# A change to a kernel

A Trainium2 kernel in raw Bass. Each change is traced through the code before it is run; then its result is given, and at the end why.

## The inputs

The reference program's inputs, by name, type and shape:

~~~text
x: float32 [8, 256, 256]
ctx_2048: float32 [8, 64, 256]
itok_Sx4_0_63: int32 [256, 4]
L0_xattn_desc_router: float32 [64, 256]
L0_xattn_W_q: float32 [256, 256]
L0_xattn_b_q: float32 [256]
L0_ffn_router_w: float32 [16, 256]
L0_ffn_e_bias: float32 [16]
L0_ffn_gate_up_proj: float32 [16, 192, 256]
L0_ffn_down_proj: float32 [16, 256, 96]
L0_ffn_shared_gate_w: float32 [96, 256]
L0_ffn_shared_up_w: float32 [96, 256]
L0_ffn_shared_down_w: float32 [256, 96]
L1_xattn_context_lens: int32 [1]
L1_xattn_Wq: float32 [256, 256]
L1_xattn_bq: float32 [256]
L1_xattn_gq: float32 [256]
L1_xattn_Wk: float32 [256, 256]
L1_xattn_bk: float32 [256]
L1_xattn_gk: float32 [256]
L1_xattn_Wv: float32 [256, 256]
L1_xattn_bv: float32 [256]
L1_xattn_Wk_img: float32 [256, 256]
L1_xattn_bk_img: float32 [256]
L1_xattn_gk_img: float32 [256]
L1_xattn_Wv_img: float32 [256, 256]
L1_xattn_bv_img: float32 [256]
L1_xattn_Wo: float32 [256, 256]
L1_xattn_bo: float32 [256]
L1_ffn_w_gate: float32 [8, 256]
L1_ffn_w1: float32 [8, 704, 256]
L1_ffn_w2: float32 [8, 256, 704]
L1_ffn_w3: float32 [8, 704, 256]
~~~

## The kernel

This version passes the check below. Parts that the changes do not touch are left out, as marked.

~~~python
import math
from contextlib import ExitStack
import numpy as np
import concourse.bass as bass
from concourse import mybir
F32 = mybir.dt.float32
BF16 = mybir.dt.bfloat16
I32 = mybir.dt.int32
ALU = mybir.AluOpType
ACT = mybir.ActivationFunctionType
AX = mybir.AxisListType
P = 128
B, S, D = 8, 256, 256
KD = D // P
NT = B * S // P
TB = S // P
NK = 64
TOPK_SETS = 4
E0, I0 = 16, 96
C0 = E0 * I0 // P + 1
E1, I1 = 8, 704
C1 = -(-I1 // P)
H, HD = 16, 16
NEG = -3.0e38
FOUND = 3.0e38
ROUND = 12582912.0
Q_IN = 128
Q_OUT = 65536.0
HALF1 = I1 // 2
W13 = 2 * I1
# ... lines 31 to 37 stand in the diff
    return [float(v) for v in c.convert(kind=np.polynomial.Polynomial).coef]
def program(nc, x_in, ctx_in, ctxT_in, itok_in, descT_in, wq0_in, bq0_in, rw0_in, ebias_in,
            gu0_in, dn0_in, wq1_in, bq1_in, gq1_in, wk1_in, bk1_in, gk1_in, wv1_in, bv1_in,
            wo1_in, bo1_in, wg1_in, wexp_in, out_rows):
    with ExitStack() as st:
        def sb(name, shape, dt=F32):
            return st.enter_context(nc.sbuf_tensor(name, shape, dt))
# ... lines 45 to 51 stand in the diff
            v = tensor[:, first:first + int(np.prod(shape))]
            names = "abcd"[:len(shape)]
            if len(shape) > 1:
                v = v.rearrange(f"p ({' '.join(names)}) -> p {' '.join(names)}",
# ... lines 56 to 62 stand in the diff
        kvar = view(wexp, 4096, B * NK // P)
        krst = view(wexp, 4100, B * NK // P)
        kdiag = view(wexp, 4608, B * NK // P, P)
# ... lines 66 to 74 left out
        negmask = view(wexp, 13568, TB, NK)
        hit = view(wexp, 13696, TB, NK)
# ... lines 77 to 81 left out
        sg0 = view(wexp, late + KD * GU0 + C0 * D, 2, 512)
        hm0 = view(wexp, late + KD * GU0 + C0 * D + 1024, 2, 512)
        h0 = view(wexp, late + KD * GU0 + C0 * D + 2048, 2, 512)
# ... lines 85 to 90 stand in the diff
        spread = arena[0:96, 1792:2560].bitcast(BF16)
        sc0 = view(arena, 2560, NT, E0)
        sel0 = view(arena, 2816, NT, E0 + 4)
# ... lines 94 to 96 left out
        shift = view(arena, 0, H * NK)
        probs = view(arena, 1024, H * NK)
        sqT = view(arena, 2048, 2, KD, S)
# ... lines 100 to 106 stand in the diff
        zz = view(arena, 1408, NT, E1)
        po = view(arena, 1536, NT, E1)
        keep = view(arena, 1664, NT, E1)
        slot = view(arena, 1792, NT, E1)
        cum = view(arena, 1920, 2, NT, E1)
        xt1 = view(arena, 0, 2, KD, P)
# ... lines 113 to 120 stand in the diff
        st6 = sb("st6", [P, TB, 6])
        mv = sb("mv", [P, TB, 2])
        mean = sb("mean", [P, NT])
        carrier = sb("carrier", [P, 1])
        ve = sb("ve", [P, NT])
        rstd = sb("rstd", [P, NT])
        mhalf = sb("mhalf", [P, 1])
        m8 = sb("m8", [P, NT, 8])
        t8 = sb("t8", [P, NT, 8])
# ... lines 130 to 143 stand in the diff
        kT = sb("kT", [P, KD, B * NK])
        vbd = sb("vbd", [P, B, H // 2, 2 * (HD + 1)])
# ... lines 146 to 148 left out
        rec1 = sb("rec1", [P, H])
        ssq = sb("ssq", [P, NT])
# ... lines 151 to 164 stand in the diff
            return ps[:, 512 * i:512 * (i + n)]
        a_exp, a_masked, a_max, a_mixed = sem("a_exp"), sem("a_masked"), sem("a_max"), sem("a_mixed")
        a_picked, a_rec, a_route, a_routed = sem("a_picked"), sem("a_rec"), sem("a_route"), sem("a_routed")
        a_scored, a_top, a_turned, a_wT = sem("a_scored"), sem("a_top"), sem("a_turned"), sem("a_wT")
        a_wts = sem("a_wts")
        b_c3, b_cT, b_down, b_hidden = sem("b_c3"), sem("b_cT"), sem("b_down"), sem("b_hidden")
        b_logits, b_max, b_prod, b_sig = sem("b_logits"), sem("b_max"), sem("b_prod"), sem("b_sig")
# ... lines 172 to 192 stand in the diff
        ln_stats, ln_turned, ln_var = sem("ln_stats"), sem("ln_turned"), sem("ln_var")
        pool_fill, pool_slot, pool_step = sem("pool_fill"), sem("pool_slot"), sem("pool_step")
# ... lines 195 to 202 stand in the diff
        def each(eng, n, lead, step, body):
            for i in range(lead):
                body(i, i)
            with eng.Fori(0, (n - lead) // step) as turn:
                for j in range(step):
                    body(turn * step + (lead + j), lead + j)
        block = st.enter_context(nc.Block())
        @block.sync
        def _(sp):
            x_v = x_in.rearrange("b (j p) d -> p (b j) d", p=P)
            half = NT // 2
            rows_v = out_rows.rearrange("(t p) d -> p t d", p=P)
# ... lines 215 to 221 left out
            for k in range(KD):
                for m, src in enumerate((wk1_in, wv1_in)):
                    sp.dma_start(wkv[:, k, m, :], src[k * P:(k + 1) * P, :]).then_inc(in_kv, 16)
                for r in range(2):
                    sp.dma_start(ctxT[:, k, :, r, :], ctxT_in[k * P:(k + 1) * P, :].rearrange(
                        "p (b n) -> p b n", b=B)).then_inc(in_kv, 16)
            for m, src in enumerate((bq1_in, gq1_in, bk1_in, gk1_in)):
                sp.dma_start(vecs[:, m, :], src).then_inc(in_kv, 16)
            sp.dma_start(bv_row, bv1_in.unsqueeze(0)).then_inc(in_kv, 16)
            sp.dma_start(rw0[:, :, :], rw0_in.rearrange("(k p) n -> p k n", p=P)).then_inc(in_rest, 16)
            sp.dma_start(ebias[:, :], ebias_in.partition_broadcast(P)).then_inc(in_rest, 16)
# ... lines 233 to 267 stand in the diff
            pool.memset(ident[:, :], 0.0).then_inc(pool_step, 1)
# ... lines 269 to 275 stand in the diff
                               base=0, pattern=[[-1, P]], channel_multiplier=1).then_inc(pool_step, 1)
            pool.affine_select(out=hmask[:, :], in_=hmask[:, :], compare_op=ALU.is_ge, fill=0.0,
                               base=0, pattern=[[-HD, H // 2]], channel_multiplier=1).then_inc(pool_step, 1)
            pool.wait_ge(pool_step, 7)
            pool.affine_select(out=hmask[:, :], in_=hmask[:, :], compare_op=ALU.is_ge, fill=0.0,
# ... lines 281 to 290 stand in the diff
            pool.wait_ge(pool_slot, 1)
            pool.affine_select(out=upper[:, :], in_=upper[:, :], compare_op=ALU.is_ge, fill=0.0,
                               base=-1, pattern=[[1, P]], channel_multiplier=-1).then_inc(pool_slot, 1)
# ... lines 294 to 302 left out
            pool.tensor_tensor(krst, kvar, mhalf[:, 0:1].broadcast_to([P, B * NK // P]), ALU.pow).then_inc(k_pow, 1)
# ... lines 304 to 306 left out
            for part in range(3):
                pool.wait_ge(pool_step, 10 + part)
# ... lines 309 to 316 stand in the diff
                for m in range(KD):
                    pool.tensor_tensor(
                        kbd[:, k % 2, m * 512:(m + 1) * 512].rearrange("p (h n) -> p h n", h=H // 2),
                        kT[:, m:m + 1, bass.ds(b * NK, NK)].broadcast_to([P, H // 2, NK]),
                        hmask[:, :].unsqueeze(2).broadcast_to([P, H // 2, NK]),
# ... lines 322 to 351 stand in the diff
                def one(b, k):
                    act.wait_ge(ln_turned, norm * B + b + 1)
                    act.activation(xnT[:, :, bass.ds(b * S, S)],
# ... lines 355 to 383 left out
            def silu_group(g, k):
                for c in range(C0):
# ... lines 386 to 388 left out
                        act.wait_ge(b_prod, i if c == 0 else i - 1)
# ... lines 390 to 396 stand in the diff
                    act.wait_ge(c_ssq, b - 1)
                for m in range(KD):
                    act.activation(sqT[:, k % 2, m, :], bank(2 + k % 2)[:, m * S:(m + 1) * S], ACT.Square,
                                   bias=vecs[:, 0, m:m + 1]).then_inc(c_sq, 1)
                    act.activation(xnT[:, m, bass.ds(b * S, S)], bank(2 + k % 2)[:, m * S:(m + 1) * S],
                                   ACT.Identity, bias=vecs[:, 0, m:m + 1]).then_inc(c_qT, 1)
# ... lines 403 to 414 left out
            def copy_probs(t, k):
                act.wait_ge(c_turned, t + 1)
                if k >= 2:
                    act.wait_ge(c_pv, t - 1)
                act.activation(pT[:, k % 2, :, :], bank(2, 2).rearrange("p (c n) -> p c n", c=8),
                               ACT.Copy).then_inc(c_pT, 1)
            def copy_att(t, k):
                act.wait_ge(c_attT, t + 1)
# ... lines 423 to 432 stand in the diff
            pick_tile(0, 0)
# ... lines 434 to 444 stand in the diff
                               scale=rstd[:, bass.ds(t, 1)]).then_inc(xr_rows, 1)
            def copy_slot_rows(i, k):
                act.wait_ge(d_xturned, i + 1)
# ... lines 448 to 466 left out
        def _(pe):
# ... lines 468 to 531 left out
            for b in range(B):
                pe.wait_ge(a_wT, b // 2 + 1)
                if b >= 2:
                    pe.wait_ge(x_new, TB * (b - 1))
                for j in range(TB):
                    t = b * TB + j
                    mm = pe.matmul(bank(6 + b % 2)[:, j * D:(j + 1) * D], wT[:, t * P:(t + 1) * P], ctx_sb[:, b, :],
# ... lines 539 to 545 stand in the diff
                for k in range(KD):
# ... lines 547 to 549 left out
            pe.wait_ge(in_ffn0, 48)
# ... lines 551 to 570 left out
            def ffn0_group(g, k):
                if k:
                    up0(g, 0, k)
                    down0(g - 1, C0 - 1, k)
                for c in range(C0 - 1):
                    if k or c >= 2:
                        pe.wait_ge(b_hidden, g * C0 + c - 1)
                    pe.matmul(bank(4 + c % 2), spread[:, c * P:(c + 1) * P], cT[:, bass.ds(g * 512, 512)],
                              start=True, stop=True).then_inc(b_spread, 1)
                    up0(g, c + 1, k)
                    down0(g, c, k)
# ... lines 582 to 605 left out
            def squares(b, k):
                pe.wait_ge(c_sq, b * KD + KD)
                for j in range(TB):
                    for m in range(KD):
                        mm = pe.matmul(bank(7)[:, bass.ds(b * TB + j, 1)], sqT[:, k % 2, m, j * P:(j + 1) * P],
                                       ones[:, 0:1], start=(m == 0), stop=(m == KD - 1))
                mm.then_inc(c_ssq, 1)
            def queries_squares(b, k):
# ... lines 614 to 620 stand in the diff
                pe.wait_ge(c_qt, t + 1)
                if k % TB == 0:
                    pe.wait_ge(c_kbd, t + KD)
                if k:
                    pe.wait_ge(c_shift, t)
# ... lines 626 to 644 left out
            def turn_att(t, k):
                pe.wait_ge(c_att, t + 1)
                if k:
                    pe.wait_ge(c_attTc, t)
                for m in range(KD):
                    mm = pe.transpose(bank(5)[:, m * P:(m + 1) * P], att[:, m * P:(m + 1) * P], ident[:, :])
                mm.then_inc(c_attT, 1)
            def project(t, k):
                pe.wait_ge(c_attTc, t + 1)
# ... lines 654 to 682 stand in the diff
            for t in range(NT):
                if t % TB == 0:
                    pe.wait_ge(ln_copied, 3 * B + t // TB + 1)
                for h in range(KD):
# ... lines 687 to 697 stand in the diff
                    pe.wait_ge(d_xt, i)
                for h in range(KD):
                    mm = pe.transpose(bank(7)[:, h * P:(h + 1) * P], xg[:, k % 2, h * P:(h + 1) * P], ident[:, :])
                mm.then_inc(d_xturned, 1)
# ... lines 702 to 732 left out
            def block_pe(i, k, more=True):
# ... lines 734 to 736 left out
                if more:
                    turn_slots(i + 1, k + 1)
# ... lines 739 to 747 stand in the diff
        @block.vector
        def _(dve):
            def stats(norm, b):
                dve.memset(carrier[:, :], 0.0)
                for j in range(TB):
                    dve.bn_stats(st6[:, j, :], x_sb[:, b * TB + j, :]).then_inc(ln_stats, 1)
                dve.wait_ge(ln_stats, (norm * B + b) * TB + TB)
                dve.memset(carrier[:, :], 0.0)
                for j in range(TB):
                    dve.bn_aggr(mv[:, j, :], st6[:, j, :]).then_inc(ln_mv, 1)
                dve.wait_ge(ln_mv, (norm * B + b) * TB + TB)
                dve.tensor_copy(mean[:, bass.ds(b * TB, TB)], mv[:, :, 0])
                dve.tensor_scalar(ve[:, bass.ds(b * TB, TB)], mv[:, :, 1], 1e-5, None,
                                  ALU.add).then_inc(ln_var, 1)
# ... lines 762 to 780 left out
            dve.wait_ge(in_x1, 16)
# ... lines 782 to 784 left out
            dve.wait_ge(in_itok, 16)
            dve.wait_ge(pool_step, 9)
# ... lines 787 to 799 stand in the diff
            dve.wait_ge(s_mask, 2 + TB * TOPK_SETS)
            def pick(b, k):
                dve.wait_ge(a_scored, 4 * (b // 4 + 1))
                pair = bass.ds(b * TB, TB)
                dve.tensor_tensor(ms[:, pair, :], bank(2, 2).rearrange("p (t n) -> p t n", t=NT)[:, pair, :],
                                  negmask, ALU.add).then_inc(a_masked, 1)
# ... lines 806 to 847 left out
            def mix_sets(b, k):
                dve.wait_ge(a_mixed, b + 1)
                for j in range(TB):
                    t = b * TB + j
                    dve.scalar_tensor_tensor(out=x_sb[:, t, :], in0=bank(6 + k % 2)[:, j * D:(j + 1) * D],
                                             scalar=recs[:, bass.ds(t, 1)], in1=x_sb[:, t, :],
                                             op0=ALU.mult, op1=ALU.add).then_inc(x_new, 1)
                dve.wait_ge(x_new, b * TB + TB)
                stats(1, b)
# ... lines 857 to 863 stand in the diff
            dve.memset(arena[:, 1024:1792], 0.0).then_inc(b_step, 1)
            dve.wait_ge(b_sig, 1)
            dve.tensor_tensor(sel0[:, :, 0:E0], sc0, ebias[:, :].unsqueeze(1).broadcast_to([P, NT, E0]),
                              ALU.add).then_inc(b_step, 1)
# ... lines 868 to 889 left out
            dve.tensor_tensor(res0, cw0, c3[:, :, 0:E0], ALU.subtract).then_inc(b_step, 1)
            dve.wait_ge(b_step, 10)
# ... lines 892 to 898 stand in the diff
                    dve.tensor_tensor(hm0[0:rows_, c % 2, :], sg0[0:rows_, c % 2, :], bank(2 + c % 2)[0:rows_, :],
                                      ALU.mult).then_inc(b_prod, 1)
                    if k or c >= 2:
                        dve.wait_ge(b_down, i if c == 0 else i - 1)
                    dve.wait_ge(b_prod, i + 1)
                    if c < C0 - 1:
                        dve.wait_ge(b_spread, g * (C0 - 1) + c + 1)
# ... lines 906 to 924 stand in the diff
            def centre(t, k):
                dve.wait_ge(c_scores, t + 1)
                s = bank(0, 2).rearrange("p (h n) -> p h n", h=H)
                dve.tensor_reduce(mx1[:, :], s, AX.X, ALU.max).then_inc(c_max, 1)
                dve.wait_ge(c_max, t + 1)
# ... lines 930 to 933 left out
            def divide(t, k):
# ... lines 935 to 938 left out
                if k:
                    dve.wait_ge(c_attT, t)
                dve.tensor_tensor(att.rearrange("p (h n) -> p h n", h=H), v[:, :, 0:HD],
                                  rec1[:, :].unsqueeze(2).broadcast_to([P, H, HD]), ALU.mult).then_inc(c_att, 1)
            def add_att(t, k):
                dve.wait_ge(c_proj, t + 1)
# ... lines 945 to 964 stand in the diff
            rows(3)
            done = [0]
            def step(instruction):
                instruction.then_inc(d_step, 1)
                done[0] += 1
# ... lines 970 to 987 stand in the diff
            dve.wait_ge(d_max, NT)
            dve.tensor_tensor(keep, key, over_experts(m8[:, :, 1]), ALU.is_ge).then_inc(kept, 1)
            dve.wait_ge(kept, 1)
# ... lines 991 to 1021 left out
            step(dve.tensor_tensor(nb, upto, nb, ALU.subtract))
            step(dve.tensor_scalar(nb, nb, float(P), 1.0, ALU.mult, ALU.add))
            step(dve.tensor_tensor(slot, slot, nb.unsqueeze(1).broadcast_to([P, NT, E1]), ALU.add))
# ... lines 1025 to 1061 stand in the diff
                if k:
                    dve.wait_ge(d_turned, i)
                dve.tensor_tensor(h1.rearrange("p (a n) -> p a n", a=2),
                                  sg1.rearrange("p (a n) -> p a n", a=2),
                                  bank(2, 2).rearrange("p (a n) -> p a n", a=2)[:, :, 0:HALF1],
# ... lines 1067 to 1076 stand in the diff
    g = {name: np.asarray(a) for name, a in inputs.items()}
    gu, dn = g["L0_ffn_gate_up_proj"], g["L0_ffn_down_proj"]
# ... lines 1079 to 1087 left out
    wexp = np.zeros((P, E1, WE), w1.dtype)
# ... lines 1089 to 1112 left out
    args.append(nc.dram_tensor("out_rows", ((NT + 1) * P, D), F32, kind="ExternalOutput").ap())
    program(nc, *args)
    return _run(nc, [feed], core_ids=[0]).results[0]["out_rows"][0:NT * P].reshape(B, S, D)
~~~

## The check

Each version is built for the chip and then run in the instruction-level simulator with its race detector on. The run must end, and the outputs must be finite and agree with the reference within bounds. A version can fail by a data race, a semaphore race, a deadlock, NaN or inf, wrong values, a read of memory that it has not written, or a refusal by the build. The simulator fills memory that was never written with NaN and refuses most reads of bytes that still belong to an earlier tile.

## Change 1, to the kernel above

~~~diff
--- before.py
+++ after.py
@@ -31,7 +31,8 @@
 WE = KD * W13 + C1 * D
 TOP1 = 2
 NBLK = (TOP1 * NT * P - E1) // P + E1
-XW = D + 4
+NSRC = TOP1 * NT
+RING = 8
 def exp_coefficients(degree=8):
     z = np.linspace(-1, 0, 4001)
     c = np.polynomial.chebyshev.Chebyshev.fit(z, np.exp(z), degree, domain=[-1, 0])
@@ -45,7 +46,7 @@
         def sem(name):
             return st.enter_context(nc.semaphore(name))
         x_sb = sb("x_sb", [P, NT, D])
-        xmem = sb("xmem", [P, NT * XW])
+        xmem = sb("xmem", [P, NT * D])
         wexp = sb("wexp", [P, E1 * WE])
         arena = sb("arena", [P, 4224])
         def view(tensor, first, *shape):
@@ -56,7 +57,7 @@
                                 **dict(zip(names[:-1], shape)))
             return v
         xnT = view(xmem, 0, KD, NT * P)
-        xr = view(xmem, 0, NT, XW)
+        xr = view(xmem, 0, NT, D)
         ctxT = view(wexp, 0, KD, B, 2, NK)
         wkv = view(wexp, 2048, KD, 2, D)
         ksq = view(wexp, 3072, KD, B * NK)
@@ -85,6 +86,7 @@
         last = 7 * WE
         kbd = view(wexp, last, 2, 1024)
         pT = view(wexp, last + 2048, 2, 8, P)
+        bo_rows = view(wexp, last + 4096, D)
         xn = view(arena, 0, 2, TB, D)
         cT = arena[0:96, 0:1024].bitcast(BF16)
         c3 = arena[:, 1024:1792].bitcast(BF16).rearrange("p (t c) -> p t c", t=NT)
@@ -100,7 +102,7 @@
         qt = view(arena, 3072, 2, KD, P)
         att = view(arena, 3584, D)
         attT = view(arena, 3840, KD, P)
-        filler = view(arena, 1024, XW)
+        filler = view(arena, 1024, D)
         li = view(arena, 1024, NT, E1)
         sh = view(arena, 1152, NT, E1)
         key = view(arena, 1280, NT, E1)
@@ -113,8 +115,10 @@
         sg1 = view(arena, 512, I1)
         h1 = view(arena, 1216, I1)
         hT = view(arena, 2176, C1, P)
-        xg = view(arena, 2944, 2, XW)
-        yb = view(arena, 3464, 2, D)
+        xg = view(arena, 2944, 2, D)
+        yb = view(arena, 3456, 2, D)
+        onehot = view(arena, 2176, RING, P)
+        placed = view(arena, 3200, RING, 2 * NBLK)
         ident = sb("ident", [P, P])
         identb = sb("identb", [P, P], BF16)
         ones = sb("ones", [P, P])
@@ -130,14 +134,13 @@
         negm = sb("negm", [P, NT])
         sums = sb("sums", [P, NT])
         recs = sb("recs", [P, NT])
-        iota64 = sb("iota64", [P, NK])
+        iota = sb("iota", [P, P])
         itok = sb("itok", [P, TB, TOPK_SETS], I32)
         bq0 = sb("bq0", [P, KD])
         rw0 = sb("rw0", [P, KD, E0])
         ebias = sb("ebias", [P, E0])
         wq1 = sb("wq1", [P, KD, D])
         wo1 = sb("wo1", [P, KD, D])
-        bo_row = sb("bo_row", [1, D])
         vecs = sb("vecs", [P, 4, KD])
         gg = sb("gg", [P, KD])
         wg1 = sb("wg1", [P, KD, E1])
@@ -151,14 +154,19 @@
         rq = sb("rq", [P, NT])
         nmr = sb("nmr", [P, NT])
         small8 = sb("small8", [P, 3, E1])
-        slot_i = sb("slot_i", [P, 2, NT], I32)
+        place = sb("place", [P, 2, NT])
+        column = sb("column", [P, 2, NT])
+        inblock = sb("inblock", [P, 2, NT])
+        rowval = sb("rowval", [P, 2, NT])
+        weight = sb("weight", [P, 2, NT])
         upper = sb("upper", [P, P])
-        slotno = sb("slotno", [P, NBLK])
+        token = sb("token", [P, NT])
+        norow = sb("norow", [P, 1])
+        slot_w = sb("slot_w", [P, NBLK])
+        slot_row = sb("slot_row", [P, NBLK], I32)
         blkno = sb("blkno", [P, NBLK])
         blk = sb("blk", [P, NBLK])
         blk_i = sb("blk_i", [P, NBLK], I32)
-        wb = sb("wb", [P, 2])
-        row_i = sb("row_i", [P, 2], I32)
         m1 = sb("m1", [P, NT])
         ps = st.enter_context(nc.psum_tensor("ps", [P, 8 * 512], F32))
         def bank(i, n=1):
@@ -172,21 +180,22 @@
         b_silu, b_spread, b_step, b_turned = sem("b_silu"), sem("b_spread"), sem("b_step"), sem("b_turned")
         b_up = sem("b_up")
         blk_ready, counted, fill_done, gg_ready = sem("blk_ready"), sem("counted"), sem("fill_done"), sem("gg_ready")
-        kept, logits_done, res_done, rest_done = sem("kept"), sem("logits_done"), sem("res_done"), sem("rest_done")
-        scattered, slot_ready = sem("scattered"), sem("slot_ready")
-        c_att, c_attT, c_attTc, c_kbd = sem("c_att"), sem("c_attT"), sem("c_attTc"), sem("c_kbd")
-        c_max, c_pT, c_probs, c_proj = sem("c_max"), sem("c_pT"), sem("c_probs"), sem("c_proj")
-        c_pv, c_q, c_qT, c_qt = sem("c_pv"), sem("c_q"), sem("c_qT"), sem("c_qt")
-        c_rec, c_rq, c_scores, c_shift = sem("c_rec"), sem("c_rq"), sem("c_scores"), sem("c_shift")
-        c_sq, c_ssq, c_turned, c_var = sem("c_sq"), sem("c_ssq"), sem("c_turned"), sem("c_var")
+        kept, res_done, rest_done, slots_known = sem("kept"), sem("res_done"), sem("rest_done"), sem("slots_known")
+        xn_stored = sem("xn_stored")
+        c_att, c_attT, c_attTc, c_biased = sem("c_att"), sem("c_attT"), sem("c_attTc"), sem("c_biased")
+        c_kbd, c_max, c_pT, c_probs = sem("c_kbd"), sem("c_max"), sem("c_pT"), sem("c_probs")
+        c_proj, c_pv, c_q, c_qT = sem("c_proj"), sem("c_pv"), sem("c_q"), sem("c_qT")
+        c_qt, c_rec, c_rq, c_scores = sem("c_qt"), sem("c_rec"), sem("c_rq"), sem("c_scores")
+        c_shift, c_sq, c_ssq, c_turned = sem("c_shift"), sem("c_sq"), sem("c_ssq"), sem("c_turned")
+        c_var = sem("c_var")
         d_added, d_down, d_hT, d_hidden = sem("d_added"), sem("d_down"), sem("d_hT"), sem("d_hidden")
-        d_logits, d_max, d_silu, d_step = sem("d_logits"), sem("d_max"), sem("d_silu"), sem("d_step")
-        d_turned, d_up, d_weight, d_wstep = sem("d_turned"), sem("d_up"), sem("d_weight"), sem("d_wstep")
+        d_logits, d_max, d_onehot, d_placed = sem("d_logits"), sem("d_max"), sem("d_onehot"), sem("d_placed")
+        d_silu, d_step, d_turned, d_up = sem("d_silu"), sem("d_step"), sem("d_turned"), sem("d_up")
         d_xt, d_xturned, d_y = sem("d_xt"), sem("d_xturned"), sem("d_y")
         dve_const = sem("dve_const")
-        in_ctx, in_exp0, in_exp7, in_ffn0 = sem("in_ctx"), sem("in_exp0"), sem("in_exp7"), sem("in_ffn0")
-        in_itok, in_kv, in_rest, in_set0 = sem("in_itok"), sem("in_kv"), sem("in_rest"), sem("in_set0")
-        in_x0, in_x1 = sem("in_x0"), sem("in_x1")
+        in_bo, in_ctx, in_exp0, in_exp7 = sem("in_bo"), sem("in_ctx"), sem("in_exp0"), sem("in_exp7")
+        in_ffn0, in_itok, in_kv, in_rest = sem("in_ffn0"), sem("in_itok"), sem("in_kv"), sem("in_rest")
+        in_set0, in_x0, in_x1 = sem("in_set0"), sem("in_x0"), sem("in_x1")
         k_copied, k_diag, k_pow, k_psum = sem("k_copied"), sem("k_diag"), sem("k_pow"), sem("k_psum")
         k_scaled, k_spread, k_sum, k_var = sem("k_scaled"), sem("k_spread"), sem("k_sum"), sem("k_var")
         ln_copied, ln_mv, ln_rows, ln_rstd = sem("ln_copied"), sem("ln_mv"), sem("ln_rows"), sem("ln_rstd")
@@ -195,8 +204,8 @@
         s_mask = sem("s_mask")
         v_psum, v_ready = sem("v_psum"), sem("v_ready")
         x_new = sem("x_new")
-        xr_extra, xr_id, xr_rows, xr_shift = sem("xr_extra"), sem("xr_id"), sem("xr_rows"), sem("xr_shift")
-        slots_x = nc.dram_tensor("slots_x", (NBLK, P, XW), F32, kind="Internal").ap()
+        xr_rows, xr_shift = sem("xr_rows"), sem("xr_shift")
+        xn_rows = nc.dram_tensor("xn_rows", ((NT + 1) * P, D), F32, kind="Internal").ap()
         xg_in = [sem("xg_in0"), sem("xg_in1")]
         XA, XB, XC = NT, NT + NT // 2, 2 * NT + NT // 2
         NG = NT // 4
@@ -233,35 +242,31 @@
             for k in range(KD):
                 sp.dma_start(gu0[:, k, :], gu0_in[k * P:(k + 1) * P, :]).then_inc(in_ffn0, 16)
             sp.dma_start(dn0, dn0_in).then_inc(in_ffn0, 16)
-            sp.dma_start(bo_row[:, :], bo1_in.unsqueeze(0)).then_inc(in_rest, 16)
             sp.dma_start(wq1[:, :, :], wq1_in.rearrange("(k p) n -> p k n", p=P)).then_inc(in_rest, 16)
             sp.dma_start(wo1[:, :, :], wo1_in.rearrange("(k p) n -> p k n", p=P)).then_inc(in_rest, 16)
             sp.dma_start(wg1[:, :, :], wg1_in.rearrange("(k p) n -> p k n", p=P)).then_inc(in_rest, 16)
-            sp.wait_ge(pool_fill, 2)
-            sp.dma_start(slots_x.rearrange("b p n -> p b n"),
-                         filler.unsqueeze(1).broadcast_to([P, NBLK, XW])).then_inc(fill_done, 16)
-            sp.dma_start(rows_v[:, NT, :], filler[:, 0:D]).then_inc(rest_done, 16)
+            xn_v = xn_rows.rearrange("(t p) d -> p t d", p=P)
+            sp.wait_ge(pool_fill, 1)
+            sp.dma_start(xn_v[:, NT, :], filler).then_inc(fill_done, 16)
+            sp.dma_start(rows_v[:, NT, :], filler).then_inc(rest_done, 16)
             sp.wait_ge(x_new, XA)
             sp.wait_ge(v_ready, 2 * B)
             for e in range(5):
                 sp.dma_start(wexp[:, e * WE:(e + 1) * WE], wexp_in[:, e, :]).then_inc(in_exp0, 16)
             sp.wait_ge(b_down, 4 * C0)
+            sp.dma_start(bo_rows, bo1_in.partition_broadcast(P)).then_inc(in_bo, 16)
             for e in range(5, 7):
                 sp.dma_start(wexp[:, e * WE:(e + 1) * WE], wexp_in[:, e, :]).then_inc(in_exp0, 16)
             sp.wait_ge(x_new, XC)
             sp.dma_start(wexp[:, last:last + WE], wexp_in[:, 7, :]).then_inc(in_exp7, 16)
             sp.dma_start(rows_v[:, 0:NT, :], x_sb[:, :, :]).then_inc(res_done, 16)
-            def load_slots(i, k):
-                if k >= 2:
-                    sp.wait_ge(d_weight, (i - 1) * 2)
-                    sp.wait_ge(d_xturned, i - 1)
-                sp.dma_start(xg[:, k % 2, :], slots_x[i, :, :]).then_inc(xg_in[k % 2], 16)
-            sp.wait_ge(scattered, 16 * 2 * NT)
-            each(sp, NBLK - 1, 2, 2, load_slots)
-            load_slots(NBLK - 1, 2)
+            for q in range(NT // 4):
+                sp.wait_ge(xr_rows, 4 * (q + 1))
+                sp.dma_start(xn_v[:, 4 * q:4 * (q + 1), :], xr[:, 4 * q:4 * (q + 1), :]).then_inc(xn_stored, 16)
             sp.wait_ge(rest_done, 16)
             sp.wait_ge(fill_done, 16)
             sp.wait_ge(res_done, 16)
+            sp.wait_ge(xn_stored, 16 * NT // 4)
             sp.wait_ge(d_added, 16 * NBLK)
         @block.gpsimd
         def _(pool):
@@ -269,7 +274,7 @@
             pool.memset(ones[:, :], 1.0).then_inc(pool_step, 1)
             pool.memset(hmask[:, :], 1.0).then_inc(pool_step, 1)
             pool.memset(mhalf[:, :], -0.5).then_inc(pool_step, 1)
-            pool.iota(iota64[:, :], [[1, NK]], base=0, channel_multiplier=0,
+            pool.iota(iota[:, :], [[1, P]], base=0, channel_multiplier=0,
                       allow_small_or_imprecise_dtypes=True).then_inc(pool_step, 1)
             pool.wait_ge(pool_step, 5)
             pool.affine_select(out=ident[:, :], in_=ident[:, :], compare_op=ALU.not_equal, fill=1.0,
@@ -281,10 +286,10 @@
                                base=HD - 1, pattern=[[HD, H // 2]], channel_multiplier=-1).then_inc(pool_step, 1)
             pool.tensor_copy(identb[:, :], ident[:, :]).then_inc(pool_step, 1)
             pool.memset(filler, 0.0).then_inc(pool_fill, 1)
-            pool.wait_ge(pool_fill, 1)
-            pool.iota(filler[:, D:D + 1].bitcast(I32), [[0, 1]], base=NT * P, channel_multiplier=1).then_inc(pool_fill, 1)
             pool.memset(upper[:, :], 1.0).then_inc(pool_slot, 1)
-            pool.iota(slotno[:, :], [[P, NBLK]], base=0, channel_multiplier=1,
+            pool.iota(token[:, :], [[P, NT]], base=-NT * P, channel_multiplier=1,
+                      allow_small_or_imprecise_dtypes=True).then_inc(pool_slot, 1)
+            pool.iota(norow[:, :], [[0, 1]], base=NT * P, channel_multiplier=1,
                       allow_small_or_imprecise_dtypes=True).then_inc(pool_slot, 1)
             pool.iota(blkno[:, :], [[1, NBLK]], base=0, channel_multiplier=0,
                       allow_small_or_imprecise_dtypes=True).then_inc(pool_slot, 1)
@@ -309,8 +314,6 @@
                 pool.affine_select(out=v, in_=v, compare_op=ALU.not_equal, fill=1.0, base=-32 * part,
                                    pattern=[[-1, E0], [0, I0]], channel_multiplier=1).then_inc(pool_step, 1)
             power(2)
-            pool.wait_ge(c_var, 1)
-            pool.tensor_tensor(rq[:, :], ssq[:, :], mhalf[:, 0:1].broadcast_to([P, NT]), ALU.pow).then_inc(c_rq, 1)
             def diagonal(b, k):
                 if k >= 2:
                     pool.wait_ge(c_scores, (b - 1) * TB)
@@ -322,30 +325,44 @@
                         ALU.mult).then_inc(c_kbd, 1)
             pool.wait_ge(x_new, XB)
             pool.wait_ge(k_scaled, KD)
-            each(pool, B, 2, 2, diagonal)
+            for b in range(2):
+                diagonal(b, b)
+            pool.wait_ge(in_bo, 16)
+            def add_bias(b, k):
+                pool.wait_ge(ln_rows, 2 * B + b + 1)
+                o = x_sb[:, bass.ds(b * TB, TB), :]
+                pool.tensor_tensor(o, o, bo_rows.unsqueeze(1).broadcast_to([P, TB, D]), ALU.add).then_inc(c_biased, 1)
+            each(pool, B, 0, 2, add_bias)
+            pool.wait_ge(c_var, 1)
+            pool.tensor_tensor(rq[:, :], ssq[:, :], mhalf[:, 0:1].broadcast_to([P, NT]), ALU.pow).then_inc(c_rq, 1)
+            with pool.Fori(1, B // 2) as pair:
+                for k in range(2):
+                    diagonal(pair * 2 + k, 2 + k)
             power(3)
-            pool.wait_ge(logits_done, 1)
-            pool.iota(xr[:, :, D].bitcast(I32), [[P, NT]], base=0, channel_multiplier=1).then_inc(xr_id, 1)
-            pool.wait_ge(fill_done, 16)
-            pool.wait_ge(slot_ready, 2)
-            pool.wait_ge(xr_extra, 3)
-            pool.wait_ge(xr_id, 1)
-            for t in range(NT):
-                pool.wait_ge(xr_rows, t + 1)
-                for w in range(2):
-                    pool.indirect_dma_start(
-                        out=slots_x.rearrange("b p n -> (b p) n"),
-                        out_offset=bass.IndirectOffsetOnAxis(ap=slot_i[:, w, t:t + 1], axis=0),
-                        in_=xr[:, t, :], in_offset=None).then_inc(scattered, 16)
-            pool.wait_ge(res_done, 16)
-            pool.wait_ge(rest_done, 16)
-            for i in range(NBLK):
+            def fetch(i):
+                if i >= 2:
+                    pool.wait_ge(d_xturned, i - 1)
+                pool.indirect_dma_start(
+                    out=xg[:, i % 2, :], out_offset=None, in_=xn_rows,
+                    in_offset=bass.IndirectOffsetOnAxis(ap=slot_row[:, i:i + 1], axis=0)).then_inc(xg_in[i % 2], 16)
+            def add_rows(i):
                 pool.wait_ge(d_y, i + 1)
                 if i:
                     pool.wait_ge(d_added, 16 * i)
                 pool.indirect_dma_start(
-                    out=out_rows, out_offset=bass.IndirectOffsetOnAxis(ap=row_i[:, i % 2:i % 2 + 1], axis=0),
+                    out=out_rows, out_offset=bass.IndirectOffsetOnAxis(ap=slot_row[:, i:i + 1], axis=0),
                     in_=yb[:, i % 2, :], in_offset=None, compute_op=ALU.add).then_inc(d_added, 16)
+            pool.wait_ge(fill_done, 16)
+            pool.wait_ge(xn_stored, 16 * NT // 4)
+            pool.wait_ge(slots_known, 2)
+            for i in range(4):
+                fetch(i)
+            pool.wait_ge(res_done, 16)
+            pool.wait_ge(rest_done, 16)
+            for i in range(NBLK):
+                add_rows(i)
+                if i + 4 < NBLK:
+                    fetch(i + 4)
         @block.scalar
         def _(act):
             def copy_rows(norm):
@@ -390,7 +407,7 @@
                     act.activation(sg0[0:rows, c % 2, :], bank(c % 2)[0:rows, :], ACT.Silu).then_inc(b_silu, 1)
             each(act, NG, 1, 1, silu_group)
             copy_rows(2)
-            act.wait_ge(in_rest, 16 * 6)
+            act.wait_ge(in_rest, 16 * 5)
             def queries(b, k):
                 act.wait_ge(c_q, b + 1)
                 if k >= 2:
@@ -423,10 +440,10 @@
                 act.activation(attT, bank(5)[:, 0:D].rearrange("p (k n) -> p k n", k=KD), ACT.Copy).then_inc(c_attTc, 1)
             act.wait_ge(c_qT, B * KD)
             def softmax_tile(t, k, more=True):
+                if k >= 2:
+                    copy_att(t - 2, k - 2)
                 if k >= 1:
                     copy_probs(t - 1, k - 1)
-                if k >= 2:
-                    copy_att(t - 2, k - 2)
                 if more:
                     pick_tile(t + 1, k + 1)
                 exp_scores(t, k)
@@ -434,11 +451,11 @@
             each(act, NT - 4, 4, 4, softmax_tile)
             for t in range(NT - 4, NT):
                 softmax_tile(t, 4 + t % 4, t < NT - 1)
+            copy_att(NT - 2, 2)
             copy_probs(NT - 1, 3)
-            copy_att(NT - 2, 2)
             copy_att(NT - 1, 3)
             copy_rows(3)
-            act.wait_ge(logits_done, 1)
+            act.wait_ge(d_logits, 1)
             act.wait_ge(xr_shift, 1)
             with act.Fori(0, NT) as t:
                 act.activation(xr[:, t, 0:D], x_sb[:, t, :], ACT.Identity, bias=nmr[:, bass.ds(t, 1)],
@@ -539,7 +556,7 @@
                                    start=True, stop=True)
                 mm.then_inc(a_mixed, 1)
             turn_rows(1)
-            pe.wait_ge(in_rest, 16 * 6)
+            pe.wait_ge(in_rest, 16 * 5)
             for t in range(NT):
                 if t % TB == 0:
                     pe.wait_ge(ln_copied, B + t // TB + 1)
@@ -614,7 +631,7 @@
                 queries(b, k)
                 if k >= 1:
                     squares(b - 1, k - 1)
-            pe.wait_ge(in_rest, 16 * 6)
+            pe.wait_ge(in_rest, 16 * 5)
             each(pe, B, 2, 2, queries_squares)
             squares(B - 1, 1)
             def scores(t, k):
@@ -654,29 +671,29 @@
                 if k:
                     pe.wait_ge(x_new, t + XB)
                 for m in range(KD):
-                    pe.matmul(bank(6)[:, 0:D], attT[:, m, :], wo1[:, m, :], start=(m == 0), stop=False)
-                pe.matmul(bank(6)[:, 0:D], ones[0:1, :], bo_row[:, :], start=False, stop=True).then_inc(c_proj, 1)
+                    mm = pe.matmul(bank(6)[:, 0:D], attT[:, m, :], wo1[:, m, :], start=(m == 0), stop=(m == KD - 1))
+                mm.then_inc(c_proj, 1)
             def attend(t, k, base=None, at_tile=0):
                 b0 = 0 if base is None else base
                 if k < NT:
                     scores(t, k)
+                if k >= 2:
+                    turn_att(t - 2, k - 2)
                 if k >= 1:
                     turn_probs(t - 1, k - 1)
                 if k >= 2:
-                    turn_att(t - 2, k - 2)
+                    project(t - 2, k - 2)
                 if k >= 1:
                     values(t - 1, k - 1, b0 + (at_tile - 1) // TB)
-                if k >= 2:
-                    project(t - 2, k - 2)
             for t in range(4):
                 attend(t, t, 0, t)
             with pe.Fori(0, B // 2 - 1) as pair:
                 for j in range(4):
                     attend(pair * 4 + (4 + j), 4 + j, pair * 2 + 2, j)
+            turn_att(NT - 2, 2)
             turn_probs(NT - 1, 3)
-            turn_att(NT - 2, 2)
+            project(NT - 2, 2)
             values(NT - 1, 3, B - 1)
-            project(NT - 2, 2)
             turn_att(NT - 1, 3)
             project(NT - 1, 3)
             turn_rows(3)
@@ -687,11 +704,18 @@
                     mm = pe.matmul(bank(6)[:, t * E1:(t + 1) * E1], xnT[:, h, t * P:(t + 1) * P], wg1[:, h, :],
                                    start=(h == 0), stop=(h == KD - 1))
             mm.then_inc(d_logits, 1)
-            pe.wait_ge(pool_slot, 4)
+            pe.wait_ge(pool_slot, 5)
             pe.wait_ge(kept, 1)
             pe.matmul(bank(4)[:, 0:NT * E1], upper[:, :], keep.rearrange("p t e -> p (t e)"), start=True, stop=True)
             pe.matmul(bank(5)[:, 0:NT * E1], ones[:, :], keep.rearrange("p t e -> p (t e)"),
                       start=True, stop=True).then_inc(counted, 1)
+            def spread_slots(n, k, last_one=False):
+                pe.wait_ge(d_onehot, n + 1)
+                pe.matmul(bank(6)[:, 0:2 * NBLK], onehot[:, k % RING, :], placed[:, k % RING, :],
+                          start=(k == 0), stop=last_one).then_inc(d_placed, 1)
+            each(pe, NSRC - RING, RING, RING, spread_slots)
+            for n in range(NSRC - RING, NSRC):
+                spread_slots(n, n, n == NSRC - 1)
             def turn_slots(i, k):
                 pe.wait_ge(xg_in[k % 2], ((i // 2) * 16 if isinstance(i, int) else (i - k % 2) * 8) + 16)
                 if k:
@@ -739,9 +763,8 @@
                 turn_hidden(i, k)
             pe.wait_ge(in_exp0, 16 * 7)
             pe.wait_ge(in_exp7, 16)
+            turn_slots(0, 0)
             pe.wait_ge(blk_ready, 1)
-            pe.wait_ge(slot_ready, 2)
-            turn_slots(0, 0)
             each(pe, NBLK - 1, 2, 2, block_pe)
             block_pe(NBLK - 1, 2, False)
             down1(NBLK - 1, 2, expert_of(NBLK - 1))
@@ -787,13 +810,13 @@
             dve.tensor_copy(hit[:, 0, 0:TB * TOPK_SETS], itok[:, :, :].rearrange("p j k -> p (j k)")).then_inc(s_mask, 1)
             dve.wait_ge(s_mask, 1)
             for j in range(TB):
-                dve.tensor_scalar(negmask[:, j, :], iota64[:, :], hit[:, 0, j * TOPK_SETS:j * TOPK_SETS + 1], None,
+                dve.tensor_scalar(negmask[:, j, :], iota[:, 0:NK], hit[:, 0, j * TOPK_SETS:j * TOPK_SETS + 1], None,
                                   ALU.is_equal).then_inc(s_mask, 1)
             for n in range(1, TOPK_SETS):
                 dve.wait_ge(s_mask, 1 + TB * n)
                 for j in range(TB):
                     o = j * TOPK_SETS + n
-                    dve.scalar_tensor_tensor(out=negmask[:, j, :], in0=iota64[:, :], scalar=hit[:, 0, o:o + 1],
+                    dve.scalar_tensor_tensor(out=negmask[:, j, :], in0=iota[:, 0:NK], scalar=hit[:, 0, o:o + 1],
                                              in1=negmask[:, j, :], op0=ALU.is_equal, op1=ALU.max).then_inc(s_mask, 1)
             dve.wait_ge(s_mask, 1 + TB * TOPK_SETS)
             dve.tensor_scalar(negmask, negmask, 1.0, -NEG, ALU.subtract, ALU.mult).then_inc(s_mask, 1)
@@ -857,7 +880,7 @@
             each(dve, B, 0, 2, mix_sets)
             rows(1)
             dve.wait_ge(ln_turned, 2 * B)
-            dve.wait_ge(in_rest, 16 * 6)
+            dve.wait_ge(in_rest, 16 * 5)
             dve.memset(sel0[:, :, E0:E0 + 4], NEG).then_inc(b_step, 1)
             dve.wait_ge(fill_done, 16)
             dve.wait_ge(rest_done, 16)
@@ -892,7 +915,15 @@
             dve.tensor_copy(c3[:, :, 32:32 + E0], res0).then_inc(b_c3, 1)
             dve.wait_ge(b_c3, 2)
             dve.tensor_tensor(c3[:, :, 64:64 + E0], res0, c3[:, :, 32:32 + E0], ALU.subtract).then_inc(b_c3, 1)
+            def add_ffn0(g):
+                dve.wait_ge(b_down, g * C0 + C0)
+                for j in range(2):
+                    t = g * 4 + j * 2
+                    o = x_sb[:, bass.ds(t, 2), :].rearrange("p t d -> p (t d)")
+                    dve.tensor_tensor(o, o, bank(6 + j), ALU.add).then_inc(x_new, 1)
             def ffn0_group(g, k):
+                if k:
+                    add_ffn0(g - 1)
                 for c in range(C0):
                     i, rows_ = g * C0 + c, P if c < C0 - 1 else I0
                     dve.wait_ge(b_silu, i + 1)
@@ -906,19 +937,14 @@
                         dve.tensor_tensor(h0[:, c % 2, :], hm0[:, c % 2, :], bank(4 + c % 2), ALU.mult).then_inc(b_hidden, 1)
                     else:
                         dve.tensor_copy(h0[0:rows_, c % 2, :], hm0[0:rows_, c % 2, :]).then_inc(b_hidden, 1)
-            def add_ffn0(g):
-                dve.wait_ge(b_down, g * C0 + C0)
-                for j in range(2):
-                    t = g * 4 + j * 2
-                    o = x_sb[:, bass.ds(t, 2), :].rearrange("p t d -> p (t d)")
-                    dve.tensor_tensor(o, o, bank(6 + j), ALU.add).then_inc(x_new, 1)
-                dve.wait_ge(x_new, g * 2 + XA + 2)
-                for j in range(2):
-                    stats(2, g * 2 + j)
-            def group_and_sums(g, k):
-                ffn0_group(g, k)
-                add_ffn0(g)
-            each(dve, NG, 1, 1, group_and_sums)
+                    if k and c in (1, 3):
+                        dve.wait_ge(x_new, g * 2 + XA)
+                        stats(2, g * 2 - 2 + c // 2)
+            each(dve, NG, 1, 1, ffn0_group)
+            add_ffn0(NG - 1)
+            dve.wait_ge(x_new, XB)
+            for b in range(B - 2, B):
+                stats(2, b)
             rows(2)
             dve.wait_ge(c_ssq, B)
             dve.tensor_scalar(ssq[:, :], bank(7)[:, 0:NT], HD / D, HD * 1e-6, ALU.mult, ALU.add).then_inc(c_var, 1)
@@ -945,20 +971,23 @@
                 dve.tensor_tensor(x_sb[:, t, :], x_sb[:, t, :], bank(6)[:, 0:D], ALU.add).then_inc(x_new, 1)
             def attend(t, k, b0, j):
                 centre(t, k)
+                if k >= 2:
+                    add_att(t - 2, k - 2)
                 if k >= 1:
                     divide(t - 1, k - 1)
                 if k >= 2:
-                    add_att(t - 2, k - 2)
                     if k % TB == 1:
                         dve.wait_ge(x_new, t - 2 + XB + 1)
                         stats(3, b0 + (j - 2) // TB)
             for t in range(4):
+                if t == 2:
+                    dve.wait_ge(c_biased, B)
                 attend(t, t, 0, t)
             with dve.Fori(0, B // 2 - 1) as pair:
                 for j in range(4):
                     attend(pair * 4 + (4 + j), 4 + j, pair * 2 + 2, j)
+            add_att(NT - 2, 2)
             divide(NT - 1, 3)
-            add_att(NT - 2, 2)
             add_att(NT - 1, 3)
             dve.wait_ge(x_new, XC)
             stats(3, B - 1)
@@ -970,18 +999,17 @@
                 dve.wait_ge(d_step, done[0])
             def over_experts(a):
                 return a.unsqueeze(2).broadcast_to([P, NT, E1])
+            dve.scalar_tensor_tensor(out=nmr[:, :], in0=mean[:, :], scalar=-1.0, in1=rstd[:, :],
+                                     op0=ALU.mult, op1=ALU.mult).then_inc(xr_shift, 1)
             dve.wait_ge(d_logits, 1)
             logits = bank(6)[:, 0:NT * E1].rearrange("p (t e) -> p t e", t=NT)
             step(dve.tensor_scalar(li, logits, float(Q_IN), ROUND, ALU.mult, ALU.add))
-            dve.sem_inc(logits_done, 1)
-            dve.scalar_tensor_tensor(out=nmr[:, :], in0=mean[:, :], scalar=-1.0, in1=rstd[:, :],
-                                     op0=ALU.mult, op1=ALU.mult).then_inc(xr_shift, 1)
             step(dve.tensor_scalar(li, li, ROUND, None, ALU.subtract))
             step(dve.tensor_reduce(m1[:, :], li, AX.X, ALU.max))
             step(dve.tensor_tensor(sh, li, over_experts(m1[:, :]), ALU.subtract))
             step(dve.tensor_scalar(sh, sh, -float(Q_IN), None, ALU.max))
             step(dve.scalar_tensor_tensor(out=key, in0=sh, scalar=float(E1),
-                                          in1=iota64[:, 0:E1].unsqueeze(1).broadcast_to([P, NT, E1]),
+                                          in1=iota[:, 0:E1].unsqueeze(1).broadcast_to([P, NT, E1]),
                                           op0=ALU.mult, op1=ALU.subtract))
             for t in range(NT):
                 dve.max(m8[:, t, :], key[:, t, :]).then_inc(d_max, 1)
@@ -1025,37 +1053,47 @@
             step(dve.tensor_tensor(slot, slot, keep, ALU.mult))
             step(dve.tensor_reduce(m1[:, :], slot, AX.X, ALU.max))
             step(dve.tensor_reduce(sums[:, :], slot, AX.X, ALU.add))
-            step(dve.tensor_tensor(sums[:, :], sums[:, :], m1[:, :], ALU.subtract))
-            step(dve.tensor_tensor(slot, slot, over_experts(m1[:, :]), ALU.is_equal))
-            dve.tensor_scalar(slot_i[:, 0, :], m1[:, :], -1.0, None, ALU.add).then_inc(slot_ready, 1)
-            dve.tensor_scalar(slot_i[:, 1, :], sums[:, :], -1.0, None, ALU.add).then_inc(slot_ready, 1)
+            dve.tensor_tensor(slot, slot, over_experts(m1[:, :]), ALU.is_equal)
+            dve.tensor_scalar(place[:, 0, :], m1[:, :], -1.0, None, ALU.add)
+            step(dve.scalar_tensor_tensor(out=place[:, 1, :], in0=sums[:, :], scalar=-1.0, in1=m1[:, :],
+                                          op0=ALU.add, op1=ALU.subtract))
+            dve.tensor_scalar(column[:, :, :], place[:, :, :], 1.0 / P, -0.498, ALU.mult, ALU.add)
             step(dve.tensor_tensor(slot, slot, po, ALU.mult))
-            step(dve.tensor_reduce(recs[:, :], slot, AX.X, ALU.add))
+            dve.tensor_reduce(weight[:, 0, :], slot, AX.X, ALU.add)
+            dve.tensor_scalar(column[:, :, :], column[:, :, :], ROUND, None, ALU.add)
             step(dve.tensor_tensor(po, po, slot, ALU.subtract))
-            dve.tensor_scalar(xr[:, :, D + 3], m1[:, :], -1.0, None, ALU.add).then_inc(xr_extra, 1)
-            dve.tensor_reduce(xr[:, :, D + 1], po, AX.X, ALU.add).then_inc(xr_extra, 1)
-            dve.wait_ge(xr_extra, 2)
-            dve.tensor_tensor(xr[:, :, D + 2], recs[:, :], xr[:, :, D + 1], ALU.subtract).then_inc(xr_extra, 1)
+            dve.tensor_reduce(weight[:, 1, :], po, AX.X, ALU.add)
+            step(dve.tensor_scalar(column[:, :, :], column[:, :, :], ROUND, None, ALU.subtract))
+            step(dve.scalar_tensor_tensor(out=inblock[:, :, :], in0=column[:, :, :], scalar=-float(P),
+                                          in1=place[:, :, :], op0=ALU.mult, op1=ALU.add))
+            dve.wait_ge(pool_slot, 5)
+            step(dve.tensor_tensor(rowval[:, :, :], token[:, :].unsqueeze(1).broadcast_to([P, 2, NT]),
+                                   inblock[:, :, :], ALU.subtract))
+            def of_pair(a, n):
+                return a[:, :, :].rearrange("p w t -> p (w t)")[:, bass.ds(n, 1)]
+            def place_pair(n, k):
+                if k >= RING:
+                    dve.wait_ge(d_placed, n - (RING - 1))
+                dve.tensor_scalar(onehot[:, k % RING, :], iota[:, :], of_pair(inblock, n), None, ALU.is_equal)
+                for m, a in enumerate((rowval, weight)):
+                    o = dve.tensor_scalar(placed[:, k % RING, m * NBLK:(m + 1) * NBLK], blkno[:, :], of_pair(column, n),
+                                          of_pair(a, n), ALU.is_equal, ALU.mult)
+                o.then_inc(d_onehot, 1)
+            each(dve, NSRC, RING, RING, place_pair)
+            dve.wait_ge(d_placed, NSRC)
+            dve.tensor_scalar(slot_row[:, :], bank(6)[:, 0:NBLK], norow[:, 0:1], None, ALU.add).then_inc(slots_known, 1)
+            dve.tensor_copy(slot_w[:, :], bank(6)[:, NBLK:2 * NBLK]).then_inc(slots_known, 1)
             step(dve.tensor_scalar(blk[:, :], blkno[:, :], upto[:, 0:1], None, ALU.is_ge))
             for e in range(1, E1 - 1):
                 step(dve.scalar_tensor_tensor(out=blk[:, :], in0=blkno[:, :], scalar=upto[:, e:e + 1], in1=blk[:, :],
                                               op0=ALU.is_ge, op1=ALU.add))
             dve.tensor_scalar(blk_i[:, :], blk[:, :], float(WE), None, ALU.mult).then_inc(blk_ready, 1)
-            dve.wait_ge(pool_slot, 4)
-            def weigh(i, k):
-                dve.wait_ge(xg_in[k % 2], ((i // 2) * 16 if isinstance(i, int) else (i - k % 2) * 8) + 16)
-                dve.tensor_scalar(wb[:, k % 2:k % 2 + 1], xg[:, k % 2, D + 3:D + 4], slotno[:, bass.ds(i, 1)],
-                                  xg[:, k % 2, D + 2:D + 3], ALU.is_equal, ALU.mult).then_inc(d_wstep, 1)
+            dve.wait_ge(slots_known, 2)
+            def weighted(i, k):
+                dve.wait_ge(d_down, i + 1)
                 if k >= 2:
                     dve.wait_ge(d_added, (i - 1) * 16)
-                dve.wait_ge(d_wstep, i + 1)
-                dve.tensor_tensor(wb[:, k % 2:k % 2 + 1], wb[:, k % 2:k % 2 + 1], xg[:, k % 2, D + 1:D + 2],
-                                  ALU.add).then_inc(d_weight, 1)
-                dve.tensor_copy(row_i[:, k % 2:k % 2 + 1], xg[:, k % 2, D:D + 1].bitcast(I32)).then_inc(d_weight, 1)
-            def weighted(i, k):
-                dve.wait_ge(d_down, i + 1)
-                dve.wait_ge(d_weight, i * 2 + 2)
-                dve.tensor_scalar(yb[:, k % 2, :], bank(6)[:, 0:D], wb[:, k % 2:k % 2 + 1], None,
+                dve.tensor_scalar(yb[:, k % 2, :], bank(6)[:, 0:D], slot_w[:, bass.ds(i, 1)], None,
                                   ALU.mult).then_inc(d_y, 1)
             def block_dve(i, k):
                 dve.wait_ge(d_silu, i + 1)
@@ -1067,10 +1105,9 @@
                                   ALU.mult).then_inc(d_hidden, 1)
                 if k:
                     weighted(i - 1, k - 1)
-                weigh(i, k)
-            each(dve, NBLK - 1, 2, 2, block_dve)
-            block_dve(NBLK - 1, 2)
-            weighted(NBLK - 1, 2)
+            each(dve, NBLK - 1, 4, 2, block_dve)
+            block_dve(NBLK - 1, 4)
+            weighted(NBLK - 1, 4)
 def kernel(**inputs):
     import concourse.bacc as _bacc
     from concourse.bass_utils import run_bass_kernel_spmd as _run
~~~

### Trace

1. Hunks in order.
- Constants: XW goes; NSRC = 32, RING = 8; NBLK = 4088//128 + 8 = 39.
- xmem and xr narrow to NT*D; bo_rows at wexp last+4096; filler and xg narrow, yb moves to 3456; onehot and placed are new in arena.
- iota64 becomes iota [P,P]; bo_row, slot_i, slotno, wb, row_i go; place, column, inblock, rowval, weight, token, norow, slot_w, slot_row come.
- Semaphores renamed; slots_x becomes DRAM xn_rows.
- SP: bo_rows load, normalised rows stored to xn_rows, slot loads gone.
- Pool: new iotas, add_bias, later rq, gather `fetch`, `add_rows`.
- ACT: copy_att before copy_probs; xr gated by d_logits.
- PE: attend reordered, bias matmul gone, spread_slots on bank 6, turn_slots(0,0) earlier.
- DVE: stats(2) inside ffn0_group, add_att before divide, new slot arithmetic, place_pair, weighted without weigh.

2. Arena extents. onehot is 2176..3200, placed 3200..3200+8*78 = 3824. cum ends at 1920+256 = 2176, so it is clear. Old owners sqT, qt and att were last read by PE before d_logits, for which DVE waits. New owners are hT 2176..2944, xg 2944..3456 and yb 3456..3968. Can a gather hit placed while PE reads it? `fetch` sits behind `slots_known, 2`, which DVE raises after `dve.wait_ge(d_placed, NSRC)`; all 32 matmuls have finished by then.

3. Is bo_rows alone in its bytes? WE = 2816+1536 = 4352, so it covers last+4096..last+4352. kbd ends at last+2048 and pT at last+4096. The definition of `late` is left out; the load waits for `b_down, 4*C0`, so all FFN0 down products are complete. Expert 7 overwrites it after x_new reaches XC = 40. DVE cannot pass XB = 24 until `dve.wait_ge(c_biased, B)` at t == 2, before add_att(0). Ordered.

4. add_bias writes x_sb after `ln_rows, 2*B + b + 1`. Whether ln_rows rises once per batch stands in left-out lines; the ln_turned count beside it does. The earlier value is needed by stats(2) and rows(2), and later readers (such as add_att, stats(3), residual store) follow c_biased. A Pool cycle? It needs kbd for b=0,1, in_bo and rows(2); none needs c_rq. DVE reaches c_var after rows(2) and c_ssq, which PE and ACT supply without c_rq. The later pairs run 1..3, giving b = 2..7, with c_scores waits 2..12.

5. FFN0 on DVE. For g=1, add_ffn0(0) waits b_down 13 and raises x_new to 18; the wait at c=1 and c=3 is 2+16 = 18, with stats 0 and 1. At g=3 x_new is 22, stats 4 and 5. The tail reaches 24 = XB, then stats 6 and 7. PE issues down0(g-1,12) inside its group g before anything needing DVE's group-g results, so the add is not stuck.

6. Attention order, middle tile t. PE: scores(t), turn_att(t-2), turn_probs(t-1), project(t-2), values(t-1). ACT: copy_att(t-2), copy_probs(t-1), exp(t). DVE: centre(t), add_att(t-2), divide(t-1). turn_att(t-2) needs divide(t-2), made in DVE's trip t-1. project(t-2) needs copy_att(t-2), first on ACT, and x_new from add_att(t-3), previous trip. values(t-1) needs copy_probs(t-1), second on ACT. divide(t-1) needs values(t-1); add_att needs project, which is earlier. No cycle. The tails 14, 15 follow the same order on all three engines.

7. Slot arithmetic. `step` increments and waits, so are the un-stepped writes safe? column is written, then the slot*po step waits; +ROUND is followed by the po step; -ROUND is itself a step. place[:,0] precedes the place[:,1] step. weight[:,0] reads slot after its step, and weight[:,1] precedes the column step. The VectorE queue is strict FIFO per the Trainium skill's PSUM page, so a later completion wait covers these predecessors.
place = 128c+r gives c + r/128 - 0.498, between -0.498 and +0.494 around c: rounding is right. place[:,1] = (sums-1)-m1, the other slot.

8. Values through PE: rowval = token-2048-r; onehot sends it to partition r, column c; norow adds 2048+r. A filled slot gives its token; an empty one gives 2048+r, inside the 2176-row xn_rows and out_rows, weight 0. Within a block the rows are distinct, which matters because the DMA page says a repeated accumulate index loses addends.

9. pool_slot: upper, token, norow, blkno, then affine_select, 5 in all; both waits ask 5. pool_fill is now 1, wait 1. in_rest is now rw0, ebias, wq1, wo1, wg1 = 5, waits 80. The two pointer scalars column and rowval/weight are both F32, so they share a dtype, as the DVE operand page demands.

10. Ring. place_pair(8) waits d_placed 1, n=31 waits 24: the reader of n-8 is done. PE: lead 8, two turns of 8, then 24..31. start only at k=0; loop k is 8..15. Stop at 31. The logits in bank 6 were read before d_onehot 1, so the first write there cannot collide. Later bank 6 writes by down1 follow xg_in, hence slots_known 2 and both DVE reads.

11. xn_rows: xr aliases xnT; ACT waits d_logits, raised by the last PE read. nmr is raised on xr_shift after rows(3). SP stores four DMAs, total 64; Pool waits 64, the full sum, plus fill_done. No partial count of the shared semaphore is used.

12. Gather loop. fetch(2) waits d_xturned 1, fetch(3) waits 2; turn_slots(0) and turn_slots(1) need only fetch(0), fetch(1) and the xt copy. After add_rows(i), fetch(i+4) waits i+3, from turn_slots(i+2) in block i+1. Block i+1 needs fetch(i+2), already issued before add_rows(i-1). Does the two-slot xg_in mix counts? A new fetch follows the transpose that consumed the previous count, so no.
yb: weighted(i) with k>=2 waits d_added 16(i-1), meaning add_rows(i-2) landed. Lead 4 makes loop calls k-1 = 3,4, so the wait is always present; (38-4)/2 = 17 trips, then 38 with k=4, even parity.

13. SBUF: the named buffers shrink overall (-256 for bo_row and -64 for xmem against about +250 floats), so space is no issue. turn_slots(0,0) before blk_ready writes bank 7 only, whose ssq was consumed earlier; blk_ready still precedes the expert-indexed matmuls.

14. No fault is established. The riskiest new access is Pool's in-place add to x_sb, closed on the writer side by `dve.wait_ge(c_biased, B)` and on the reader side by the ln_rows wait, whose increment line is unseen. Next is the xg overlay on placed, closed by `dve.wait_ge(d_placed, NSRC)`. The forecast is that the version passes; a data race on x_sb is the leading alternative.

Verdict before the run: it passes the check (chance of passing: 83 in 100).

### Result

The version passed the check.

## Why change 1 passed

A near version failed with a data race:

~~~text
RaceCondition: Single-core race (core 0)
WRITE(arena) without proper synchronization with prior op READ(arena) that updates d_added to 32, but this WRITE only waited on d_added >= 16. The prior op is SDMA packets on SWDGE queue 0 (qPoolDynamic) engines 0,1,2,3,4,5,6,7,8,9,10,11,12,13,14,15 (#6 on engine 0).
Prior Instruction I-408 :  PL DMACopy out=[dt.float32@out_rows_set:[[256, 2176], [1, 256]]] in=[dt.float32@arena_set+3712:[[4224, 128], [1, 256]], dt.int32@slot_row_set+1:[[39, 128], [1, 1]], R[Pool_last_index_406]] queue=qPoolDynamic mode=Copy oob_is_err=True cce_op=AluOpType.add single_packet=False ant_dge_precooked=False  update:S[d_added]+=16
[cut]
~~~

From that version to this one:

~~~diff
--- before.py
+++ after.py
@@ -1106,7 +1106,7 @@
                 if k:
                     weighted(i - 1, k - 1)
-            each(dve, NBLK - 1, 2, 2, block_dve)
-            block_dve(NBLK - 1, 2)
-            weighted(NBLK - 1, 2)
+            each(dve, NBLK - 1, 4, 2, block_dve)
+            block_dve(NBLK - 1, 4)
+            weighted(NBLK - 1, 4)
 def kernel(**inputs):
     import concourse.bacc as _bacc
~~~

The easiest place to break was the reuse of `yb`. `weighted(i, k)` overwrites `yb[:, k % 2, :]` while the accumulate DMA of `add_rows(i-2)` may still read it. Only `if k >= 2:` followed by `dve.wait_ge(d_added, (i - 1) * 16)` orders the pair. Since k is a build-time trip index, the lead decides whether the wait is emitted.

With lead 4, loop trips have k = 4, 5 and call `weighted` with k-1 = 3, 4. The tail uses 3 and 4, so every reuse waits. Only i = 0 and 1, which have no predecessor, skip it.

The near version's lead of 2 gives loop k = 2, 3, hence `weighted` with 1, 2. At i = 4 it emits `weighted(3, 1)` with no wait. DVE's last wait was 16, from `weighted(2, 2)`. The message agrees: the source is arena+3712 = 3456+256 (`yb` slot 1), the index is `slot_row`+1 (block 1), the read raises d_added to 32, and the write waited for 16.

The older kernel kept lead 2 safely because `weigh(i, k)`, one call earlier with its own k >= 2, waited `(i - 1) * 16`. This change removed `weigh`. The code and message decide this; the DMA page likewise makes the completion semaphore the ordering.

The trace in hindsight. The forecast was right. Step 12 decided it: "Lead 4 makes loop calls k-1 = 3,4, so the wait is always present", with 17 trips and then block 38; all three recount correctly. The closing step nevertheless ranked `x_sb` and the `xg` overlay as riskiest, ahead of `yb`.

Step 13's "about +250 floats" holds only as a net figure: the new buffers add 255 and `iota` adds 64 more, 319 in all, less 75 for the dropped `slot_i`, `slotno`, `wb` and `row_i`, which leaves 244. Removals are 395 per partition, so the total still shrinks by 76.

Step 4 rested on the left-out `ln_rows` increments, and step 3 on the left-out `late`. The pass settles both for the simulator, and also shows no deadlock found there. Nothing was run on a chip.

To carry over. When a helper that carried a buffer-reuse wait is removed from a partly unrolled loop, evaluate each remaining build-time guard with the index actually passed (here k-1), and check that the lead makes every loop trip emit the wait.
